# A change to a kernel

A Trainium2 kernel in raw Bass. Each change is traced through the code before it is run; then its result is given, and at the end why.

## The inputs

The reference program's inputs, by name, type and shape:

~~~text
x: float32 [64, 128, 512]
ctx_2048: float32 [64, 128, 512]
L0_attn_Wq: float32 [512, 512]
L0_attn_bq: float32 [512]
L0_attn_Wk: float32 [512, 512]
L0_attn_bk: float32 [512]
L0_attn_Wv: float32 [512, 512]
L0_attn_bv: float32 [512]
L0_attn_Wo: float32 [512, 512]
L0_attn_bo: float32 [512]
L0_xattn_Wi: float32 [1536, 16]
L0_xattn_bi: float32 [16]
L0_xattn_Wf: float32 [1536, 16]
L0_xattn_bf: float32 [16]
L0_xattn_ln_scale: float32 [512]
L0_ffn_select_weight: float32 [8, 512, 8]
L0_ffn_select_mean_diff: float32 [8, 512]
L0_ffn_imp_center: float32 [8]
L0_ffn_imp_slope: float32 [8]
L0_ffn_lora_update: float32 [8, 512, 8]
L0_ffn_lora_degen: float32 [8, 512, 8]
L0_ffn_bias_w: float32 [8, 512]
L0_ffn_debias_w: float32 [8, 512]
~~~

## The kernel

This version passes the check below. Parts that the changes do not touch are left out, as marked.

~~~python
from collections import namedtuple
from contextlib import ExitStack
import concourse.bass as bass
from concourse import mybir
ALU = mybir.AluOpType
ACT = mybir.ActivationFunctionType
AX_X = mybir.AxisListType.X
F32 = mybir.dt.float32
F32R = mybir.dt.float32r
BF16 = mybir.dt.bfloat16
P = 128
NT = 64
E = 512
CH = E // P
H = 16
D = E // H
HD = D + 1
G = 16
GW = 32 + H
TW = P + 4
NX = 8
NR = 8
NW = 2 * NX * NR + NX
NL = NX * NR + NX
LN_EPS = 1e-5
ML_EPS = 1e-6
LAGS = 6
PADS = 5
PEEL = 10
WARM = 62
class Tile:
    def __init__(self, k, regs=None, dma=None, u=None):
        self.k, self.regs, self.dma, self.u = k, regs, dma, u
    def older(self, n):
        return Tile(self.k - n, self.regs, self.dma, self.u)
    def parity(self):
        return self.k % 2
    def real(self):
        return self.regs is not None or 0 <= self.k < NT
    def index(self):
        return self.k if self.u is None else self.u * 2 + self.k
def upto(tile, back=0):
    if tile.regs is None:
        return min(max(tile.k + 1 - back, 0), NT)
    return tile.regs[tile.k + 1 - back]
def upto_quarter(tile, j):
    if tile.regs is None:
        return 4 * tile.k + j + 1
    return tile.regs[("quarter", 4 * tile.k + j + 1)]
def landed(tile, pieces):
    if tile.dma is None:
        return 16 * pieces * (tile.k // 2 + 1)
    return tile.dma[(pieces, tile.k // 2 + 1)]
def stored(tile):
    return 16 * tile.k if tile.dma is None else tile.dma[("out", tile.k)]
def bass_decoder(nc, x, ctx, wq, wk, wv, wo, bqkv, bo, rope, ident, mask_l, mask_r, head_rows,
                 w_gate, b_gate, ln_scale, w_expert, debias, degen, expert_rows, out):
    with ExitStack() as stack:
        def sb(name, shape, dt=F32):
            return stack.enter_context(nc.sbuf_tensor(name, shape, dt))
        def sem(name):
            return stack.enter_context(nc.semaphore(name))
# ... lines 63 to 71 left out
        pair_l = sb("pair_l", [P, P], BF16)
        pair_r = sb("pair_r", [P, P], BF16)
        wg_sb = sb("wg_sb", [P, 3, CH, GW])
        wg_ctx = sb("wg_ctx", [P, CH, GW])
        bg_sb = sb("bg_sb", [GW, 1])
        lns_sb = sb("lns_sb", [P, E])
        wx_sb = sb("wx_sb", [P, CH, NW])
        debias_sb = sb("debias_sb", [P, CH, NX])
        wx_prod = sb("wx_prod", [P, CH, NW])
        wx_shift = sb("wx_shift", [P, NW])
        degen_sb = sb("degen_sb", [NL, E])
        xrow_sb = sb("xrow_sb", [P, 3, NX])
        half_neg = sb("half_neg", [P, H])
        xb = [sb(f"xb{i}", [P, E]) for i in range(2)]
        xr = [sb(f"xr{i}", [P, E]) for i in range(2)]
        x_high = sb("x_high", [P, CH, P], F32R)
        x_low = sb("x_low", [P, CH, P], F32R)
        QT = sb("QT", [P, E])
        KT = sb("KT", [P, E])
        v_sb = sb("v_sb", [P, E])
        VG = sb("VG", [P, 4, CH, D])
        neg_max = sb("neg_max", [P, 4, 4])
        ex = sb("ex", [P, 4, 4, 32])
        PT = sb("PT", [P, 4, 4, 32])
        w_sum = sb("w_sum", [P, 4, 4])
        w_rec = sb("w_rec", [P, 4, 4])
        O_high = sb("O_high", [P, E], F32R)
        O_low = sb("O_low", [P, E], F32R)
        r1 = sb("r1", [P, E])
        st1 = sb("st1", [P, 6])
        mv1 = sb("mv1", [P, 2])
        ve1 = sb("ve1", [P, 1])
        rs1 = sb("rs1", [P, 1])
        x1 = [sb(f"x1_{i}", [P, E]) for i in range(2)]
        cb = [sb(f"cb{i}", [P, E]) for i in range(2)]
        c1 = [sb(f"c1_{i}", [P, H, D]) for i in range(2)]
        x1T = [sb(f"x1T{i}", [P, CH, P]) for i in range(2)]
        cT = [sb(f"cT{i}", [P, CH, P]) for i in range(2)]
        gs = sb("gs", [GW, P])
        g_abs = sb("g_abs", [GW, P])
        g_neg = sb("g_neg", [H, P])
        g_exp = sb("g_exp", [GW, P])
        g_ln = sb("g_ln", [H, P])
        Fs = sb("Fs", [H, P])
        M_row = sb("M_row", [H, P])
# ... lines 117 to 119 left out
        Dx = [sb(f"Dx{i}", [P, 4, CH, P]) for i in range(2)]
        v_dram = nc.dram_tensor("v_rows", (2, P, E), F32, kind="Internal").ap()
        m_dram = nc.dram_tensor("m_rows", (2, H, P), F32, kind="Internal").ap()
        HT = sb("HT", [P, CH, P])
        Hs = sb("Hs", [P, CH, TW])
        h_abs = sb("h_abs", [P, H])
        h_n1 = sb("h_n1", [P, H])
        h_n2 = sb("h_n2", [P, H])
        h_nn = sb("h_nn", [P, H])
        sq = sb("sq", [P, H, D])
        h_var = sb("h_var", [P, H])
        h_ve = sb("h_ve", [P, H])
        h_rs = sb("h_rs", [P, H])
        r2 = sb("r2", [P, E])
        st2 = sb("st2", [P, 6])
        mv2 = sb("mv2", [P, 2])
        ve2 = sb("ve2", [P, 1])
        rs2 = sb("rs2", [P, 1])
        x2 = [sb(f"x2_{i}", [P, E]) for i in range(2)]
        rs2sq = sb("rs2sq", [P, 1])
        x2sq = [sb(f"x2sq{i}", [P, 1]) for i in range(2)]
        x2T = sb("x2T", [P, CH, P])
        fz = sb("fz", [P, 2 * NX * NR])
        fz2 = sb("fz2", [P, NX, NR])
        f_sc = sb("f_sc", [P, NX])
        f_n1 = sb("f_n1", [P, NX])
        f_n2 = sb("f_n2", [P, NX])
        f_n3 = sb("f_n3", [P, NX])
        f_s = sb("f_s", [P, NX])
        f_u = sb("f_u", [P, NX])
        f_v = sb("f_v", [P, NX])
        f_e = sb("f_e", [P, NX])
        f_e1 = sb("f_e1", [P, NX])
        gate = sb("gate", [P, NX])
        g_max = sb("g_max", [P, 1])
        g_key = sb("g_key", [P, NX])
        g_kmax = sb("g_kmax", [P, 1])
        g_rest = [sb(f"g_rest{i}", [P, 1]) for i in range(2)]
        L = sb("L", [P, NL])
        LT = sb("LT", [NL, P])
        y3 = [sb(f"y3_{i}", [P, E]) for i in range(2)]
        st3 = sb("st3", [P, 6])
        mv3 = sb("mv3", [P, 2])
        ve3 = sb("ve3", [P, 1])
        rs3 = sb("rs3", [P, 1])
        nm3 = sb("nm3", [P, 1])
        yo = sb("yo", [P, E])
        quad = stack.enter_context(nc.psum_tensor("quad", [P, 4, 512], F32))
        bank = {i: stack.enter_context(nc.psum_tensor(f"bank{i}", [P, 512], F32)) for i in range(4, 8)}
        once = """const_in w_in bias_step prod_set shift_ps scale_set
            shift_set pads_set high_set low_set center_set mean_set""".split()
        each = """xT_ps xhigh_sb xlow_sb q_ps k_ps v_ps QT_sb KT_sb v_sb xres_sb
            S_ps max_sb sub_sb ex_sb sum_sb rec_sb exn_sb PT_sb
            O_ps Ohigh_sb Olow_sb proj_ps r1_sb st1_sb mv1_sb ve1_sb rs1_sb x1_sb
            x1T_ps x1T_sb cT_ps cT_sb c1_sb gate_ps gs_sb gsum_sb gabs_sb gexp_sb gln_sb
            Fs_sb a_sb M_sb FM_sb aT_ps acol_sb QK_ps HT_ps HT_sb H_ps Hs_sb sq_sb
            habs_sb hn1_sb hn2_sb hnn_sb hvar_sb hve_sb hrs_sb y1_sb y2_sb r2_sb
            st2_sb mv2_sb ve2_sb rs2_sb x2_sb rs2sq_sb
            x2T_ps x2T_sb F_ps fz_sb fz2_sb fn1_sb fn2_sb fn3_sb fs_sb fu_sb fv_sb fe_sb fe1_sb
            gate_sb gmax_sb gkey_sb gkmax_sb oh_sb L_sb LT_ps LT_sb Y_ps y3_sb st3_sb mv3_sb
            ve3_sb rs3_sb nm3_sb yo_sb""".split()
        four = "Dx_sb Dm_sb C_sb".split()
        two = "x_in c_in r_in mb_in v_in".split()
        semaphores = {n: sem(n) for n in once + each + ["y_out", "m_out", "v_out"]}
        semaphores |= {n: [sem(f"{n}{j}") for j in range(4)] for n in four}
        semaphores |= {n: [sem(f"{n}{j}") for j in range(2)] for n in two}
        s = namedtuple("Semaphores", semaphores)(**semaphores)
        w_in = [[Dx[0][:, i].rearrange("p c n -> p (c n)") for i in range(CH)],
                [Dx[1][:, i].rearrange("p c n -> p (c n)") for i in range(CH)],
                [Mb[0][:, 4 * c:4 * c + 4, :].rearrange("p g n -> p (g n)") for c in range(CH)],
                [Mb[1][:, 4 * c:4 * c + 4, :].rearrange("p g n -> p (g n)") for c in range(CH)]]
        bias_in = [t[0:1, :] for t in (y3[0], y3[1], yo)]
        bias_rest = [t[0:1, :] for t in (x1[0], x1[1], x2[0])]
# ... lines 193 to 199 left out
        CONST_IN = 16 * len(consts)
        def flat(t):
            return t[:].rearrange("p w v n -> p (w v n)")
        def chunks(t):
            return t[:].rearrange("p c n -> p (c n)")
        def edge(eng, t, *pairs):
            if t.regs is None:
                for semaphore, back in pairs:
                    eng.wait_ge(semaphore, upto(t, back))
        def steps(eng, step, stop=NT):
            for k in range(PEEL):
                step(Tile(k))
            with eng.Fori(PEEL // 2, stop // 2) as u:
                regs = {k: eng.snap(u * 2 + k) for k in range(-LAGS - 2, 3)}
                dma = {(n, k): eng.snap(u * (16 * n) + 16 * n * k) for n in (1, 4) for k in range(-1, 2)}
                dma |= {("out", k): eng.snap(u * 32 + 16 * k) for k in range(-LAGS, 3)}
                for k in range(2):
                    step(Tile(k, regs, dma, u))
            for k in range(stop, NT + LAGS):
                step(Tile(k))
# ... lines 220 to 222 left out
        def _(sp):
            sp.wait_ge(s.center_set, 1)
            for dst, src in consts:
                sp.dma_start(dst, src).then_inc(s.const_in, 16)
            def load_x(t):
                for w in range(4):
                    rows = xb[t.parity()][32 * w:32 * w + 32, :]
                    sp.dma_start(rows, x_v[t.index(), w]).then_inc(
                        s.x_in[t.parity()], 16)
            def load_res(t):
                sp.dma_start(xr[t.parity()][:], x[t.index()]).then_inc(s.r_in[t.parity()], 16)
            def load_ctx(t):
                sp.dma_start(cb[t.parity()][:], ctx[t.index()]).then_inc(s.c_in[t.parity()], 16)
            def store(t):
                sp.wait_ge(s.yo_sb, upto(t))
                sp.dma_start(out[t.index()], yo[:]).then_inc(s.y_out, 16)
            def spread_M(t):
                sp.wait_ge(s.M_sb, upto(t))
                edge(sp, t, (s.Dx_sb[3], 2))
                sp.dma_start(m_dram[t.parity()], M_row[:]).then_inc(s.m_out, 16)
                sp.wait_ge(s.m_out, stored(t.older(-1)))
                sp.dma_start(Mb[t.parity()][:], m_dram[t.parity()].unsqueeze(0).broadcast_to([P, H, P])).then_inc(
                    s.mb_in[t.parity()], 16)
            def store_v(t):
                sp.wait_ge(s.v_sb, upto(t))
                sp.dma_start(v_dram[t.parity()], v_sb[:]).then_inc(s.v_out, 16)
            def load_VG(t):
                sp.wait_ge(s.v_out, stored(t.older(-1)))
                sp.wait_ge(s.O_ps, upto(t, 1))
                source = v_dram[t.parity()].rearrange("(u m) (h d) -> (m h) u d", m=8, d=D)
                sp.dma_start(VG[:].rearrange("p w c d -> p (w c) d"), source).then_inc(s.v_in[t.parity()], 16)
            load_x(Tile(0))
            load_res(Tile(0))
            load_ctx(Tile(0))
            for n, w in enumerate((wq, wk, wv, wo)):
                for c in range(CH):
                    sp.dma_start(w_in[n][c], w[c * P:(c + 1) * P]).then_inc(s.w_in, 16)
            load_x(Tile(1))
            def step(a):
                n2, n1, c, f = a.older(-2), a.older(-1), a.older(1), a.older(6)
                if n2.real():
                    sp.wait_ge(s.xT_ps, upto(n2, 2))
                    load_x(n2)
                if a.real():
                    store_v(a)
                if n1.real():
                    sp.wait_ge(s.r1_sb, upto(n1, 2))
                    load_res(n1)
                if f.real():
                    store(f)
                if a.real():
                    load_VG(a)
                if c.real():
                    spread_M(c)
                if n1.real():
                    sp.wait_ge(s.c1_sb, upto(n1, 2))
                    load_ctx(n1)
            steps(sp, step, NT - 2)
            sp.wait_ge(s.y_out, 16 * NT)
        @block.tensor
        def _(pe):
            mm = nc.tensor.matmul
            def transposes(dst, src):
                for c in range(CH):
                    last = nc.tensor.transpose(dst[:, c * P:(c + 1) * P], src[:, c * P:(c + 1) * P], id_sb[:])
                return last
            def bias(b, n):
                mm(bank[b][:], ones_bf[:], bias3[:, n * E:(n + 1) * E], start=True, stop=False)
            def product(b, high, low, n, first):
                for c in range(CH):
                    mm(bank[b][:], high[:, c, :], w_high[n][:, c, :], start=first and c == 0, stop=False)
                    mm(bank[b][:], high[:, c, :], w_low[n][:, c, :], start=False, stop=False)
                for c in range(CH):
                    last = mm(bank[b][:], low[:, c, :], w_high[n][:, c, :], start=False, stop=c == CH - 1)
                return last
            def p_xT(t):
                pe.wait_ge(s.x_in[t.parity()], landed(t, 4))
                if t.regs is not None or t.k >= 1:
                    pe.wait_ge(s.x1T_sb, upto(t, 2))
                edge(pe, t, (s.r1_sb, 2), (s.cT_sb, 2))
                transposes(bank[5], xb[t.parity()]).then_inc(s.xT_ps, 1)
            def p_q(t):
                if t.k == 0 and t.regs is None:
                    pe.wait_ge(s.low_set, 4)
                pe.wait_ge(s.xlow_sb, upto(t))
                edge(pe, t, (s.xhigh_sb, 0), (s.QT_sb, 1), (s.fn1_sb, 5))
                bias(4, 0)
                product(4, x_high, x_low, 0, False).then_inc(s.q_ps, 1)
            def p_k(t):
                pe.wait_ge(s.x2T_sb, upto(t, 4))
                edge(pe, t, (s.xhigh_sb, 0), (s.xlow_sb, 0), (s.Hs_sb, 3), (s.y3_sb, 6), (s.LT_sb, 6))
                bias(6, 1)
                product(6, x_high, x_low, 1, False).then_inc(s.k_ps, 1)
            def p_v(t):
                pe.wait_ge(s.acol_sb, upto(t, 2))
                edge(pe, t, (s.xhigh_sb, 0), (s.xlow_sb, 0))
                bias(7, 2)
                product(7, x_high, x_low, 2, False).then_inc(s.v_ps, 1)
            def a_S(t):
                for j in range(4):
                    pe.wait_ge(s.C_sb[j], upto(t, 2))
                edge(pe, t, (s.QT_sb, 0), (s.KT_sb, 0), (s.Ohigh_sb, 1), (s.Olow_sb, 1))
                for w in range(4):
                    rows = slice(32 * w, 32 * w + 32)
# ... lines 327 to 335 left out
            def a_O(t):
                pe.wait_ge(s.pads_set, PADS)
                pe.wait_ge(s.PT_sb, upto(t))
                pe.wait_ge(s.v_in[t.parity()], landed(t, 1))
                edge(pe, t, (s.Hs_sb, 2), (s.sub_sb, 0), *[(s.C_sb[j], 2) for j in range(4)])
                for v in range(4):
                    for w in range(4):
                        for c in range(4):
                            rows = slice(32 * c, 32 * c + 32)
                            last = mm(quad[32 * w:32 * w + 32, c, 32 * v:32 * v + 32], VG[rows, w, v, :],
                                      PT[rows, w, v, :], start=True, stop=True, skip_group_check=True,
                                      tile_position=(32 * c, 32 * w))
                last.then_inc(s.O_ps, 1)
            def a_proj(t):
                pe.wait_ge(s.Olow_sb, upto(t))
                edge(pe, t, (s.Ohigh_sb, 0), (s.cT_sb, 0), (s.xlow_sb, -1), (s.x1T_sb, 1))
                high = O_high[:].rearrange("p (c n) -> p c n", n=P)
                low = O_low[:].rearrange("p (c n) -> p c n", n=P)
                product(5, high, low, 3, True).then_inc(s.proj_ps, 1)
            def m_cT(t):
                pe.wait_ge(s.c_in[t.parity()], landed(t, 1))
                edge(pe, t, (s.xlow_sb, 0), (s.r1_sb, 1), (s.x1T_sb, 1))
                transposes(bank[5], cb[t.parity()]).then_inc(s.cT_ps, 1)
            def m_x1T(t):
                pe.wait_ge(s.x1_sb, upto(t))
                edge(pe, t, (s.cT_sb, 0), (s.xlow_sb, -1), (s.r1_sb, 0))
                transposes(bank[5], x1[t.parity()]).then_inc(s.x1T_ps, 1)
            def m_gate(t):
                pe.wait_ge(s.v_sb, upto(t, -1))
                pe.wait_ge(s.x1T_sb, upto(t))
                edge(pe, t, (s.cT_sb, 0), (s.acol_sb, 1), (s.Hs_sb, 2))
                for n in range(CH):
                    mm(bank[7][0:GW, 0:P], wg_sb[:, 0, n, :], x1T[t.parity()][:, n, :], start=(n == 0),
                       stop=(n == CH - 1), skip_group_check=True, tile_position=(0, 0))
                    last = mm(bank[7][64:64 + GW, 0:P], wg_ctx[:, n, :], cT[t.parity()][:, n, :], start=(n == 0),
                              stop=(n == CH - 1), skip_group_check=True, tile_position=(0, 64))
                last.then_inc(s.gate_ps, 1)
            def m_aT(t):
                pe.wait_ge(s.pads_set, PADS)
                pe.wait_ge(s.FM_sb, upto(t))
                pe.wait_ge(s.HT_sb, upto(t, 1))
                edge(pe, t, (s.gsum_sb, 0), (s.a_sb, 0), (s.HT_sb, 1))
                nc.tensor.transpose(bank[7][:, 0:GW], gs[:], id_sb[0:GW, 0:GW]).then_inc(s.aT_ps, 1)
            def m_QK(t):
                for j in range(3):
                    pe.wait_ge(s.Dm_sb[j], upto(t))
                edge(pe, t, (s.x1T_sb, 0), (s.cT_sb, 0), (s.sub_sb, -1), (s.Ohigh_sb, -1), (s.Olow_sb, -1))
                for n in range(CH):
                    for j in range(4):
                        rows = slice(32 * j, 32 * j + 32)
                        last = mm(quad[:, j, n * P:(n + 1) * P], cT[t.parity()][rows, n, :], x1T[t.parity()][rows, n, :],
                                  start=True, stop=True)
                last.then_inc(s.QK_ps, 1)
            def m_HT(t):
                pe.wait_ge(s.c1_sb, upto(t))
                for j in range(4):
                    pe.wait_ge(s.C_sb[j], upto(t))
                pe.wait_ge(s.gsum_sb, upto(t, -1))
                edge(pe, t, (s.Hs_sb, 1), (s.acol_sb, 0))
                for n in range(CH):
                    for j in range(4):
                        last = mm(bank[7][32 * j:32 * j + 32, n * P:(n + 1) * P], c1[t.parity()][:, 4 * n + j, :],
                                  Dx[t.parity()][:, j, n, :], start=True, stop=True, skip_group_check=True,
                                  tile_position=(0, 32 * j))
                last.then_inc(s.HT_ps, 1)
            def m_H(t):
                pe.wait_ge(s.HT_sb, upto(t))
                pe.wait_ge(s.sub_sb, upto(t, -2))
                edge(pe, t, (s.Hs_sb, 1))
                for n in range(CH):
                    last = mm(quad[:, n, P:P + TW], HT[:, n, :], head_t[:], start=True, stop=True, skip_group_check=True)
                last.then_inc(s.H_ps, 1)
            def x_x2T(t):
                pe.wait_ge(s.x2_sb, upto(t))
                edge(pe, t, (s.Hs_sb, -1), (s.y3_sb, 2), (s.KT_sb, -3), (s.LT_sb, 2))
                transposes(bank[6], x2[t.parity()]).then_inc(s.x2T_ps, 1)
            def x_F(t):
                pe.wait_ge(s.x2T_sb, upto(t))
                pe.wait_ge(s.QT_sb, upto(t, -4))
                edge(pe, t, (s.KT_sb, -4))
                for c in range(CH):
                    last = mm(bank[4][:, 0:NW], x2T[:, c, :], wx_sb[:, c, :], start=(c == 0), stop=(c == CH - 1))
                last.then_inc(s.F_ps, 1)
            def x_LT(t):
                pe.wait_ge(s.L_sb, upto(t))
                pe.wait_ge(s.KT_sb, upto(t, -5))
                edge(pe, t, (s.Hs_sb, -2), (s.y3_sb, 1), (s.x2T_sb, -1))
                nc.tensor.transpose(bank[6][0:NL, 0:P], L[:], id_sb[:]).then_inc(s.LT_ps, 1)
            def x_Y(t):
                pe.wait_ge(s.LT_sb, upto(t))
                pe.wait_ge(s.Hs_sb, upto(t, -3))
                edge(pe, t, (s.x2T_sb, -1), (s.KT_sb, -5))
                mm(bank[6][:], LT[:], degen_sb[:], start=True, stop=True).then_inc(s.Y_ps, 1)
            pe.wait_ge(s.const_in, CONST_IN)
            pe.wait_ge(s.prod_set, 3)
            pe.wait_ge(s.pads_set, PADS)
            for _ in range(WARM):
                mm(bank[5][:, 0:P], ones_bf[:], ones_bf[:], start=True, stop=True)
# ... lines 434 to 481 left out
        def _(act):
            go = nc.scalar.activation
            def p_xT(t):
                act.wait_ge(s.xT_ps, upto(t))
                edge(act, t, (s.q_ps, 1), (s.k_ps, 1), (s.v_ps, 1))
                go(chunks(x_high), bank[5][:], ACT.Copy).then_inc(s.xhigh_sb, 1)
            def p_v(t):
                act.wait_ge(s.v_ps, upto(t))
                if t.regs is not None or t.k >= 1:
                    act.wait_ge(s.v_out, stored(t))
                go(v_sb[:], bank[7][:], ACT.Copy).then_inc(s.v_sb, 1)
            def a_exp(t):
                act.wait_ge(s.sub_sb, upto(t))
                edge(act, t, (s.sum_sb, 1), (s.PT_sb, 1))
                go(flat(ex), flat(ex), ACT.Exp).then_inc(s.ex_sb, 1)
            def a_O(t):
                act.wait_ge(s.O_ps, upto(t))
                edge(act, t, (s.proj_ps, 1))
                go(O_high[:].rearrange("p (g c n) -> p c g n", c=4, n=2),
                   quad[:, :, 0:P].rearrange("p c (g n) -> p c g n", n=2), ACT.Copy).then_inc(s.Ohigh_sb, 1)
            def m_cT(t):
                act.wait_ge(s.cT_ps, upto(t))
                edge(act, t, (s.gate_ps, 2), (s.QK_ps, 2))
                go(chunks(cT[t.parity()]), bank[5][:], ACT.Copy).then_inc(s.cT_sb, 1)
            def m_HT(t):
                act.wait_ge(s.HT_ps, upto(t))
                edge(act, t, (s.H_ps, 1))
                go(chunks(HT), bank[7][:], ACT.Copy).then_inc(s.HT_sb, 1)
            def m_x1T(t):
                act.wait_ge(s.x1T_ps, upto(t))
                edge(act, t, (s.gate_ps, 2), (s.QK_ps, 2))
                go(chunks(x1T[t.parity()]), bank[5][:], ACT.Copy).then_inc(s.x1T_sb, 1)
            def m_gs(t):
                act.wait_ge(s.gate_ps, upto(t))
                edge(act, t, (s.aT_ps, 1))
                go(gs[:], bank[7][0:GW, 0:P], ACT.Identity, bias=bg_sb[:]).then_inc(s.gs_sb, 1)
            def m_softplus(t):
                act.wait_ge(s.gsum_sb, upto(t))
                go(g_abs[32:GW, :], gs[32:GW, :], ACT.Abs).then_inc(s.gabs_sb, 1)
                act.wait_ge(s.gabs_sb, upto(t))
                go(g_exp[32:GW, :], g_abs[32:GW, :], ACT.Exp, scale=-1.0).then_inc(s.gexp_sb, 1)
                edge(act, t, (s.Fs_sb, 1))
                go(g_neg[:], gs[32:GW, :], ACT.Relu, scale=-1.0)
                act.wait_ge(s.gexp_sb, upto(t))
                go(g_ln[:], g_exp[32:GW, :], ACT.Ln, bias=1.0).then_inc(s.gln_sb, 1)
            def m_acol(t):
                act.wait_ge(s.aT_ps, upto(t))
                edge(act, t, (s.hn1_sb, 2), (s.c1_sb, 2))
                go(a_col[t.parity()][:], bank[7][:, 0:GW], ACT.Copy)
                go(eFM[t.parity()][:], bank[7][:, 32:32 + H], ACT.Exp, scale=-1.0).then_inc(s.acol_sb, 1)
            def m_Dx(t, j):
                if j == 2:
                    act.wait_ge(s.mb_in[t.parity()], landed(t, 1))
                    act.wait_ge(s.acol_sb, upto(t))
                    act.wait_ge(s.HT_ps, upto(t, 2))
                for n in range(CH):
                    h = 4 * n + j
                    last = go(Dx[t.parity()][:, j, n, :], Mb[t.parity()][:, h, :], ACT.Exp,
                              bias=a_col[t.parity()][:, h:h + 1], scale=-1.0)
                last.then_inc(s.Dx_sb[j], 1)
            def m_Hs(t):
                act.wait_ge(s.H_ps, upto(t))
                edge(act, t, (s.hn1_sb, 1), (s.y1_sb, 1))
                go(Hs[:], quad[:, :, P:P + TW], ACT.Copy).then_inc(s.Hs_sb, 1)
            def r_abs(t):
                act.wait_ge(s.Hs_sb, upto(t))
                edge(act, t, (s.hn1_sb, 1))
                go(h_abs[:].rearrange("p (c j) -> p c j", j=4), Hs[:, :, P:TW], ACT.Abs).then_inc(s.habs_sb, 1)
            def r_sq(t):
                act.wait_ge(s.Hs_sb, upto(t))
                edge(act, t, (s.hvar_sb, 1))
                go(sq[:].rearrange("p (c j) d -> p c (j d)", j=4), Hs[:, :, 0:P], ACT.Square, scale=float(D) ** -0.5).then_inc(s.sq_sb, 1)
            def x_x2T(t):
                act.wait_ge(s.x2T_ps, upto(t))
                edge(act, t, (s.F_ps, 1))
                go(chunks(x2T), bank[6][:], ACT.Copy).then_inc(s.x2T_sb, 1)
            def x_exp(t):
                act.wait_ge(s.fv_sb, upto(t))
                edge(act, t, (s.fe1_sb, 1))
                go(f_e[:], f_v[:], ACT.Exp, scale=-1.0).then_inc(s.fe_sb, 1)
            def x_LT(t):
                act.wait_ge(s.LT_ps, upto(t))
                edge(act, t, (s.Y_ps, 1))
                go(LT[:], bank[6][0:NL, 0:P], ACT.Copy).then_inc(s.LT_sb, 1)
            def x_yo(t):
                act.wait_ge(s.nm3_sb, upto(t))
                if t.regs is not None or t.k >= 1:
                    act.wait_ge(s.y_out, stored(t))
                go(yo[:], y3[t.parity()][:], ACT.Identity, bias=nm3[:], scale=rs3[:]).then_inc(s.yo_sb, 1)
            nc.scalar.preload_act_table_set("natural_log_exp_and_others")
            act.wait_ge(s.const_in, CONST_IN)
            act.wait_ge(s.w_in, 16 * 4 * CH)
            act.wait_ge(s.scale_set, 1)
            for n in range(4):
                for c in range(CH):
                    last = go(w_high[n][:, c, :], w_in[n][c], ACT.Copy)
                last.then_inc(s.high_set, 1)
            act.wait_ge(s.low_set, 4)
            act.wait_ge(s.pads_set, PADS)
            def step(a):
                b, c, d, e, f, g = [a.older(n) for n in range(1, 7)]
                if a.real():
                    p_xT(a)
                if c.real():
                    m_gs(c)
                    m_softplus(c)
                if g.real():
                    x_LT(g)
                if d.real():
                    m_HT(d)
                if b.real():
                    a_exp(b)
                if d.real():
                    m_Hs(d)
                if b.real():
                    m_cT(b)
                if d.real():
                    r_abs(d)
                    r_sq(d)
                if f.real():
                    x_exp(f)
                if c.real():
                    m_acol(c)
                if b.real():
                    a_O(b)
                if c.real():
                    m_Dx(c, 2)
                    m_Dx(c, 0)
                    m_Dx(c, 1)
                if e.real():
                    x_x2T(e)
                if a.real():
                    p_v(a)
                if c.real():
                    m_Dx(c, 3)
                if g.real():
                    x_yo(g)
                if b.real():
                    m_x1T(b)
            steps(act, step)
        @block.gpsimd
        def _(pool):
            tt = nc.gpsimd.tensor_tensor
            def p_xres(t):
                pool.wait_ge(s.r_in[t.parity()], landed(t, 1))
                pool.wait_ge(s.r1_sb, upto(t, 2))
                tt(xr[t.parity()][:], xr[t.parity()][:], bo_sb[:], ALU.add).then_inc(s.xres_sb, 1)
            def a_scale(t):
                pool.wait_ge(s.rec_sb, upto(t))
                tt(ex[:], ex[:], w_rec[:].unsqueeze(3).broadcast_to([P, 4, 4, 32]), ALU.mult).then_inc(s.exn_sb, 1)
            def m_mask(t, j):
                pool.wait_ge(s.pads_set, PADS)
                pool.wait_ge(s.Dx_sb[j], upto(t))
                nc.gpsimd.affine_select(Dx[t.parity()][:, j], Dx[t.parity()][:, j], compare_op=ALU.is_ge, fill=0.0, base=0,
                                        pattern=[[0, CH], [1, P]],
                                        channel_multiplier=-1).then_inc(s.Dm_sb[j], 1)
            def m_c1(t):
                pool.wait_ge(s.acol_sb, upto(t))
                pool.wait_ge(s.c_in[t.parity()], landed(t, 1))
                pool.wait_ge(s.HT_ps, upto(t, 2))
                tt(c1[t.parity()][:, :, 0:D - 1], cb[t.parity()][:].rearrange("p (h d) -> p h d", d=D)[:, :, 0:D - 1],
                   a_col[t.parity()][:, 16:16 + H].unsqueeze(2).broadcast_to([P, H, D - 1]),
                   ALU.subtract).then_inc(s.c1_sb, 1)
            def r_pow(t):
                pool.wait_ge(s.hve_sb, upto(t))
                edge(pool, t, (s.y1_sb, 1))
                tt(h_rs[:], h_ve[:], half_neg[:], ALU.pow).then_inc(s.hrs_sb, 1)
            def r_y2(t):
                pool.wait_ge(s.y1_sb, upto(t))
                tt(r2[:], r2[:], lns_sb[:], ALU.mult).then_inc(s.y2_sb, 1)
            def r_r2(t):
                pool.wait_ge(s.y2_sb, upto(t))
                pool.wait_ge(s.x1_sb, upto(t, -1))
                tt(r2[:], r2[:], x1[t.parity()][:], ALU.add).then_inc(s.r2_sb, 1)
            def rsqrt(t, ve, rs, ve_sem, rs_sem, used):
                pool.wait_ge(ve_sem, upto(t))
                edge(pool, t, (used, 1))
                tt(rs[:], ve[:], half_neg[:, 0:1], ALU.pow).then_inc(rs_sem, 1)
            def r_nn(t):
                pool.wait_ge(s.pads_set, PADS)
                pool.wait_ge(s.hn1_sb, upto(t))
                nc.gpsimd.tensor_scalar(h_n2[:], h_n1[:], ML_EPS, 1e18, ALU.add, ALU.min).then_inc(s.hn2_sb, 1)
                pool.wait_ge(s.hn2_sb, upto(t))
                edge(pool, t, (s.hve_sb, 1))
                tt(h_nn[:], h_n2[:], h_n2[:], ALU.mult).then_inc(s.hnn_sb, 1)
            def x_score(t):
                pool.wait_ge(s.fn3_sb, upto(t))
                tt(f_s[:], f_sc[:], f_n3[:], ALU.mult).then_inc(s.fs_sb, 1)
                pool.wait_ge(s.fs_sb, upto(t))
                tt(f_u[:], f_s[:], xrow_sb[:, 0, :], ALU.subtract).then_inc(s.fu_sb, 1)
                pool.wait_ge(s.fu_sb, upto(t))
                edge(pool, t, (s.fe_sb, 1))
                tt(f_v[:], f_u[:], xrow_sb[:, 1, :], ALU.mult).then_inc(s.fv_sb, 1)
            def x_nm(t):
                edge(pool, t, (s.yo_sb, 1))
                pool.wait_ge(s.pads_set, PADS)
                pool.wait_ge(s.rs3_sb, upto(t))
                nc.gpsimd.tensor_scalar(nm3[:], mv3[:, 0:1], rs3[:], -1.0, ALU.mult, ALU.mult).then_inc(s.nm3_sb, 1)
            pool.wait_ge(s.const_in, CONST_IN)
            nc.gpsimd.memset(half_neg[:], -0.5).then_inc(s.pads_set, 1)
            for i in range(2):
                last = nc.gpsimd.memset(c1[i][:], 1.0)
            last.then_inc(s.pads_set, 1)
            tt(wg_ctx[:], wg_sb[:, 1], wg_sb[:, 2], ALU.add).then_inc(s.mean_set, 1)
            for j in range(4):
                pool.wait_ge(s.mean_set, 1 + j)
                place = wg_ctx[32 * j:32 * j + 32].rearrange("p c n -> p (c n)")[:, 16 + j:CH * GW:GW + 4]
                nc.gpsimd.memset(place, 1.0 / D).then_inc(s.mean_set, 1)
            pool.wait_ge(s.mean_set, 5)
            pool.wait_ge(s.pads_set, PADS)
            pool.wait_ge(s.high_set, 4)
            for c in range(CH):
                last = tt(w_low[3][:, c, :], w_in[3][c], w_high[3][:, c, :], ALU.subtract)
            last.then_inc(s.low_set, 1)
            def step(a):
                b, c, d, e, f = [a.older(n) for n in range(1, 6)]
                if d.real():
                    r_r2(d)
                if c.real():
                    m_mask(c, 0)
                    m_mask(c, 1)
                if b.real():
                    rsqrt(b, ve1, rs1, s.ve1_sb, s.rs1_sb, s.x1_sb)
                if c.real():
                    m_mask(c, 3)
                if a.real():
                    p_xres(a)
                    a_scale(a)
                if d.real():
                    rsqrt(d, ve2, rs2, s.ve2_sb, s.rs2_sb, s.x2_sb)
                if e.real():
                    x_score(e)
                if c.real():
                    r_nn(c)
                if b.real():
                    m_c1(b)
                if c.real():
                    r_pow(c)
                if f.real():
                    rsqrt(f, ve3, rs3, s.ve3_sb, s.rs3_sb, s.yo_sb)
                    x_nm(f)
                if c.real():
                    r_y2(c)
                if b.real():
                    m_mask(b, 2)
            steps(pool, step)
        @block.vector
        def _(dve):
            tt = nc.vector.tensor_tensor
            ts = nc.vector.tensor_scalar
            stt = nc.vector.scalar_tensor_tensor
            red = nc.vector.tensor_reduce
            def turn(dst, b, order):
                return nc.vector.transpose(dst[:].rearrange(order + " -> p h g n", h=H, n=2), bank[b][:])
            def p_QT(t):
                dve.wait_ge(s.q_ps, upto(t))
                edge(dve, t, (s.S_ps, 1))
                turn(QT, 4, "p (g h n)").then_inc(s.QT_sb, 1)
            def p_KT(t):
                dve.wait_ge(s.k_ps, upto(t))
                edge(dve, t, (s.S_ps, 1))
                turn(KT, 6, "p (g n h)").then_inc(s.KT_sb, 1)
            def p_low(t):
                dve.wait_ge(s.xhigh_sb, upto(t))
                edge(dve, t, (s.q_ps, 1), (s.k_ps, 1), (s.v_ps, 1))
                tt(chunks(x_low), bank[5][:], chunks(x_high), ALU.subtract).then_inc(s.xlow_sb, 1)
            scores = quad[:, :, 0:P].rearrange("p w (v n) -> p w v n", n=32)
            def a_max(t):
                dve.wait_ge(s.S_ps, upto(t))
                red(neg_max[:], scores, AX_X, ALU.max, negate=True).then_inc(s.max_sb, 1)
            def a_sub(t):
                dve.wait_ge(s.max_sb, upto(t))
                edge(dve, t, (s.PT_sb, 1))
                tt(ex[:], scores, neg_max[:].unsqueeze(3).broadcast_to([P, 4, 4, 32]), ALU.add).then_inc(s.sub_sb, 1)
            def a_sum(t):
                dve.wait_ge(s.ex_sb, upto(t))
                red(w_sum[:], ex[:], AX_X, ALU.add).then_inc(s.sum_sb, 1)
            def a_rec(t):
                dve.wait_ge(s.sum_sb, upto(t))
                edge(dve, t, (s.exn_sb, 1))
                nc.vector.reciprocal(w_rec[:], w_sum[:]).then_inc(s.rec_sb, 1)
            def a_PT(t):
                dve.wait_ge(s.exn_sb, upto(t))
                edge(dve, t, (s.O_ps, 1))
                nc.vector.transpose(flat(PT), flat(ex)).then_inc(s.PT_sb, 1)
            def a_low(t):
                dve.wait_ge(s.Ohigh_sb, upto(t))
                edge(dve, t, (s.proj_ps, 1))
                tt(O_low[:].rearrange("p (g c n) -> p c g n", c=4, n=2),
                   quad[:, :, 0:P].rearrange("p c (g n) -> p c g n", n=2),
                   O_high[:].rearrange("p (g c n) -> p c g n", c=4, n=2), ALU.subtract).then_inc(s.Olow_sb, 1)
            def norm_stats(t, r, st, mv, ve, st_sem, mv_sem, ve_sem):
                edge(dve, t, (ve_sem, 1))
                nc.vector.bn_stats(st[:], r[:]).then_inc(st_sem, 1)
                dve.wait_ge(s.pads_set, PADS)
                dve.wait_ge(st_sem, upto(t))
                nc.vector.bn_aggr(mv[:], st[:]).then_inc(mv_sem, 1)
                dve.wait_ge(mv_sem, upto(t))
                ts(ve[:], mv[:, 1:2], LN_EPS, None, ALU.add).then_inc(ve_sem, 1)
            def a_r1(t):
                dve.wait_ge(s.proj_ps, upto(t))
                dve.wait_ge(s.xres_sb, upto(t))
                tt(r1[:], bank[5][:], xr[t.parity()][:], ALU.add).then_inc(s.r1_sb, 1)
            def a_stats(t):
                dve.wait_ge(s.r1_sb, upto(t))
                edge(dve, t, (s.rs1_sb, 1))
                norm_stats(t, r1, st1, mv1, ve1, s.st1_sb, s.mv1_sb, s.ve1_sb)
            def a_x1(t):
                dve.wait_ge(s.rs1_sb, upto(t))
                edge(dve, t, (s.r2_sb, 2), (s.x1T_ps, 2))
                ts(x1[t.parity()][:], r1[:], mv1[:, 0:1], rs1[:], ALU.subtract, ALU.mult).then_inc(s.x1_sb, 1)
            def m_gsum(t):
                dve.wait_ge(s.gs_sb, upto(t))
                tt(gs[:], bank[7][64:64 + GW, 0:P], gs[:], ALU.add).then_inc(s.gsum_sb, 1)
            def m_scan(t):
                dve.wait_ge(s.gln_sb, upto(t))
                nc.vector.tensor_tensor_scan(Fs[:], g_neg[:], g_ln[:], 0.0, ALU.add,
                                             ALU.add).then_inc(s.Fs_sb, 1)
                dve.wait_ge(s.Fs_sb, upto(t))
                tt(gs[0:H, :], gs[0:H, :], Fs[:], ALU.add).then_inc(s.a_sb, 1)
                dve.wait_ge(s.a_sb, upto(t))
                if t.regs is not None or t.k >= 1:
# ... lines 804 to 808 left out
            def m_C(t, j):
                dve.wait_ge(s.QK_ps, upto(t))
                dve.wait_ge(s.Dm_sb[j], upto(t))
                stt(out=Dx[t.parity()][:, j], in0=quad[:, j, :].rearrange("p (c n) -> p c n", n=P),
                    scalar=float(D) ** -0.5, in1=Dx[t.parity()][:, j], op0=ALU.mult, op1=ALU.mult).then_inc(s.C_sb[j], 1)
            def r_norm(t):
                dve.wait_ge(s.habs_sb, upto(t))
                dve.wait_ge(s.acol_sb, upto(t))
                edge(dve, t, (s.hn2_sb, 1))
                tt(h_n1[:], h_abs[:], eFM[t.parity()][:], ALU.max).then_inc(s.hn1_sb, 1)
            def quads(t):
                return t[:].rearrange("p (c j) -> p c j", j=4)
            def r_var(t):
                dve.wait_ge(s.sq_sb, upto(t))
                red(h_var[:], sq[:], AX_X, ALU.add).then_inc(s.hvar_sb, 1)
                dve.wait_ge(s.hvar_sb, upto(t))
                dve.wait_ge(s.hnn_sb, upto(t))
                edge(dve, t, (s.hrs_sb, 1))
                stt(out=h_ve[:], in0=h_nn[:], scalar=ML_EPS, in1=h_var[:], op0=ALU.mult, op1=ALU.add).then_inc(s.hve_sb, 1)
            def r_y(t):
                dve.wait_ge(s.hrs_sb, upto(t))
                dve.wait_ge(s.x2_sb, upto(t, 1))
                tt(r2[:].rearrange("p (c j d) -> p c j d", j=4, d=D),
                   Hs[:, :, 0:P].rearrange("p c (j d) -> p c j d", d=D),
                   quads(h_rs).unsqueeze(3).broadcast_to([P, CH, 4, D]), ALU.mult).then_inc(s.y1_sb, 1)
            def r_stats(t):
                dve.wait_ge(s.r2_sb, upto(t))
                edge(dve, t, (s.rs2_sb, 1))
                norm_stats(t, r2, st2, mv2, ve2, s.st2_sb, s.mv2_sb, s.ve2_sb)
            def r_x2(t):
                dve.wait_ge(s.rs2_sb, upto(t))
                tt(rs2sq[:], rs2[:], rs2[:], ALU.mult).then_inc(s.rs2sq_sb, 1)
                dve.wait_ge(s.y3_sb, upto(t, 2))
                edge(dve, t, (s.x2T_ps, 2))
                ts(x2[t.parity()][:], r2[:], mv2[:, 0:1], rs2[:], ALU.subtract, ALU.mult)
                dve.wait_ge(s.rs2sq_sb, upto(t))
                ts(x2sq[t.parity()][:], mv2[:, 1:2], rs2sq[:], float(E), ALU.mult, ALU.mult).then_inc(s.x2_sb, 1)
            nw = NX * NR
            def x_shift(t):
                dve.wait_ge(s.F_ps, upto(t))
                edge(dve, t, (s.L_sb, 1), (s.fn2_sb, 1))
                tt(fz[:], bank[4][:, 0:2 * nw], wx_shift[:, 0:2 * nw], ALU.subtract).then_inc(s.fz_sb, 1)
                stt(out=f_n1[:], in0=bank[4][:, 2 * nw:NW], scalar=-2.0, in1=wx_shift[:, 2 * nw:NW],
                    op0=ALU.mult, op1=ALU.add).then_inc(s.fn1_sb, 1)
            def x_choose(t):
                dve.wait_ge(s.fz_sb, upto(t))
                tt(fz2[:], fz[:, 0:nw].rearrange("p (n r) -> p n r", r=NR),
                   fz[:, 0:nw].rearrange("p (n r) -> p n r", r=NR), ALU.mult).then_inc(s.fz2_sb, 1)
                dve.wait_ge(s.fn1_sb, upto(t))
                dve.wait_ge(s.x2_sb, upto(t))
                ts(f_n2[:], f_n1[:], x2sq[t.parity()][:], None, ALU.add).then_inc(s.fn2_sb, 1)
                dve.wait_ge(s.fz2_sb, upto(t))
                red(f_sc[:], fz2[:], AX_X, ALU.add)
                dve.wait_ge(s.fn2_sb, upto(t))
                nc.vector.reciprocal(f_n3[:], f_n2[:]).then_inc(s.fn3_sb, 1)
            def x_gate(t):
                dve.wait_ge(s.fe_sb, upto(t))
                ts(f_e1[:], f_e[:], 1.0, None, ALU.add).then_inc(s.fe1_sb, 1)
                dve.wait_ge(s.fe1_sb, upto(t))
# ... lines 868 to 884 left out
            def x_y3(t):
                dve.wait_ge(s.Y_ps, upto(t))
                dve.wait_ge(s.x2_sb, upto(t))
                edge(dve, t, (s.yo_sb, 2))
                stt(out=y3[t.parity()][:], in0=x2[t.parity()][:], scalar=g_rest[t.parity()][:], in1=bank[6][:],
                    op0=ALU.mult, op1=ALU.add).then_inc(s.y3_sb, 1)
            def x_stats(t):
                dve.wait_ge(s.y3_sb, upto(t))
                edge(dve, t, (s.rs3_sb, 1))
                norm_stats(t, y3[t.parity()], st3, mv3, ve3, s.st3_sb, s.mv3_sb, s.ve3_sb)
            nc.vector.memset(bg_sb[:], 0.0).then_inc(s.center_set, 1)
            nc.vector.memset(bias3[:], 0.0)
            nc.vector.memset(ones_f[:], 1.0).then_inc(s.pads_set, 1)
            nc.vector.memset(ones_bf[:], 1.0).then_inc(s.pads_set, 1)
            nc.vector.memset(pair_l[:], 0.0).then_inc(s.center_set, 1)
            nc.vector.memset(pair_r[:], 0.0).then_inc(s.center_set, 1)
            nc.vector.memset(head_t[:], 0.0).then_inc(s.center_set, 1)
            dve.wait_ge(s.center_set, 4)
            def pairs(t, rows, n):
                if t is pair_l:
                    return t[rows, :].rearrange("p (g h n) -> p g h n", h=H, n=2)[:, :, :, n]
                return t[rows, :].rearrange("p (g n h) -> p g n h", h=H, n=2)[:, :, n, :]
# ... lines 907 to 921 left out
            nc.vector.tensor_copy(head_t[:, P:TW], id_sb[:, D - 1:P:D])
            tt(head_t[:, 0:P], head_t[:, 0:P], id_sb[:], ALU.add).then_inc(s.pads_set, 1)
            dve.wait_ge(s.w_in, 16 * 4 * CH)
            for c in range(CH):
# ... lines 926 to 1007 left out
def kernel(**inputs):
# ... lines 1009 to 1018 left out
    cos2, sin2 = np.concatenate([cos, cos], 1), np.concatenate([-sin, sin], 1)
    scale = D ** -0.5
    rope = np.stack([cos2 * scale, sin2 * scale, cos2, sin2], 1).astype(np.float32)
    row_i, col_i = np.arange(P) % 8, np.arange(4 * P) % 8
    mask_l, mask_r = np.zeros((P, P)), np.zeros((P, 4 * P))
# ... lines 1024 to 1030 left out
    def flat(a):
        return a.transpose(1, 0, 2).reshape(E, NX * NR)
    def gate_rows(a_i, a_f):
        rows = np.zeros((GW, a_i.shape[1]), a_i.dtype)
        rows[0:H], rows[32:GW] = a_i, a_f
        return rows
# ... lines 1037 to 1057 left out
    for name, a in arrays.items():
        a = np.ascontiguousarray(a)
        ins[f"in_{name}"] = a
        args[name] = nc.dram_tensor(f"in_{name}", a.shape, mybir.dt.from_np(a.dtype), kind="ExternalInput").ap()
    out = nc.dram_tensor("out_dram", (NT, P, E), F32, kind="ExternalOutput").ap()
# ... lines 1063 to 1065 left out
~~~

## The check

Each version is built for the chip and then run in the instruction-level simulator with its race detector on. The run must end, and the outputs must be finite and agree with the reference within bounds. A version can fail by a data race, a semaphore race, a deadlock, NaN or inf, wrong values, a read of memory that it has not written, or a refusal by the build. The simulator fills memory that was never written with NaN and refuses most reads of bytes that still belong to an earlier tile.

## Change 1, to the kernel above

~~~diff
--- before.py
+++ after.py
@@ -25,7 +25,7 @@
 LN_EPS = 1e-5
 ML_EPS = 1e-6
 LAGS = 6
-PADS = 5
+PADS = 4
 PEEL = 10
 WARM = 62
 class Tile:
@@ -81,7 +81,6 @@
         wx_shift = sb("wx_shift", [P, NW])
         degen_sb = sb("degen_sb", [NL, E])
         xrow_sb = sb("xrow_sb", [P, 3, NX])
-        half_neg = sb("half_neg", [P, H])
         xb = [sb(f"xb{i}", [P, E]) for i in range(2)]
         xr = [sb(f"xr{i}", [P, E]) for i in range(2)]
         x_high = sb("x_high", [P, CH, P], F32R)
@@ -101,6 +100,7 @@
         st1 = sb("st1", [P, 6])
         mv1 = sb("mv1", [P, 2])
         ve1 = sb("ve1", [P, 1])
+        ln1 = sb("ln1", [P, 1])
         rs1 = sb("rs1", [P, 1])
         x1 = [sb(f"x1_{i}", [P, E]) for i in range(2)]
         cb = [sb(f"cb{i}", [P, E]) for i in range(2)]
@@ -129,11 +129,13 @@
         sq = sb("sq", [P, H, D])
         h_var = sb("h_var", [P, H])
         h_ve = sb("h_ve", [P, H])
+        h_ln = sb("h_ln", [P, H])
         h_rs = sb("h_rs", [P, H])
         r2 = sb("r2", [P, E])
         st2 = sb("st2", [P, 6])
         mv2 = sb("mv2", [P, 2])
         ve2 = sb("ve2", [P, 1])
+        ln2 = sb("ln2", [P, 1])
         rs2 = sb("rs2", [P, 1])
         x2 = [sb(f"x2_{i}", [P, E]) for i in range(2)]
         rs2sq = sb("rs2sq", [P, 1])
@@ -161,6 +163,7 @@
         st3 = sb("st3", [P, 6])
         mv3 = sb("mv3", [P, 2])
         ve3 = sb("ve3", [P, 1])
+        ln3 = sb("ln3", [P, 1])
         rs3 = sb("rs3", [P, 1])
         nm3 = sb("nm3", [P, 1])
         yo = sb("yo", [P, E])
@@ -170,14 +173,14 @@
             shift_set pads_set high_set low_set center_set mean_set""".split()
         each = """xT_ps xhigh_sb xlow_sb q_ps k_ps v_ps QT_sb KT_sb v_sb xres_sb
             S_ps max_sb sub_sb ex_sb sum_sb rec_sb exn_sb PT_sb
-            O_ps Ohigh_sb Olow_sb proj_ps r1_sb st1_sb mv1_sb ve1_sb rs1_sb x1_sb
+            O_ps Ohigh_sb Olow_sb proj_ps r1_sb st1_sb mv1_sb ve1_sb ln1_sb rs1_sb x1_sb
             x1T_ps x1T_sb cT_ps cT_sb c1_sb gate_ps gs_sb gsum_sb gabs_sb gexp_sb gln_sb
             Fs_sb a_sb M_sb FM_sb aT_ps acol_sb QK_ps HT_ps HT_sb H_ps Hs_sb sq_sb
-            habs_sb hn1_sb hn2_sb hnn_sb hvar_sb hve_sb hrs_sb y1_sb y2_sb r2_sb
-            st2_sb mv2_sb ve2_sb rs2_sb x2_sb rs2sq_sb
+            habs_sb hn1_sb hn2_sb hnn_sb hvar_sb hve_sb hln_sb hrs_sb y1_sb y2_sb r2_sb
+            st2_sb mv2_sb ve2_sb ln2_sb rs2_sb x2_sb rs2sq_sb
             x2T_ps x2T_sb F_ps fz_sb fz2_sb fn1_sb fn2_sb fn3_sb fs_sb fu_sb fv_sb fe_sb fe1_sb
             gate_sb gmax_sb gkey_sb gkmax_sb oh_sb L_sb LT_ps LT_sb Y_ps y3_sb st3_sb mv3_sb
-            ve3_sb rs3_sb nm3_sb yo_sb""".split()
+            ve3_sb ln3_sb rs3_sb nm3_sb yo_sb""".split()
         four = "Dx_sb Dm_sb C_sb".split()
         two = "x_in c_in r_in mb_in v_in".split()
         semaphores = {n: sem(n) for n in once + each + ["y_out", "m_out", "v_out"]}
@@ -377,8 +380,6 @@
                 edge(pe, t, (s.gsum_sb, 0), (s.a_sb, 0), (s.HT_sb, 1))
                 nc.tensor.transpose(bank[7][:, 0:GW], gs[:], id_sb[0:GW, 0:GW]).then_inc(s.aT_ps, 1)
             def m_QK(t):
-                for j in range(3):
-                    pe.wait_ge(s.Dm_sb[j], upto(t))
                 edge(pe, t, (s.x1T_sb, 0), (s.cT_sb, 0), (s.sub_sb, -1), (s.Ohigh_sb, -1), (s.Olow_sb, -1))
                 for n in range(CH):
                     for j in range(4):
@@ -568,6 +569,20 @@
                 if t.regs is not None or t.k >= 1:
                     act.wait_ge(s.y_out, stored(t))
                 go(yo[:], y3[t.parity()][:], ACT.Identity, bias=nm3[:], scale=rs3[:]).then_inc(s.yo_sb, 1)
+            def rsqrt(t, ve, ln, rs, ve_sem, ln_sem, rs_sem, used):
+                act.wait_ge(ve_sem, upto(t))
+                go(ln[:], ve[:], ACT.Ln).then_inc(ln_sem, 1)
+                act.wait_ge(ln_sem, upto(t))
+                edge(act, t, (used, 1))
+                go(rs[:], ln[:], ACT.Exp, scale=-0.5).then_inc(rs_sem, 1)
+            def n_1(t):
+                rsqrt(t, ve1, ln1, rs1, s.ve1_sb, s.ln1_sb, s.rs1_sb, s.x1_sb)
+            def n_h(t):
+                rsqrt(t, h_ve, h_ln, h_rs, s.hve_sb, s.hln_sb, s.hrs_sb, s.y1_sb)
+            def n_2(t):
+                rsqrt(t, ve2, ln2, rs2, s.ve2_sb, s.ln2_sb, s.rs2_sb, s.x2_sb)
+            def n_3(t):
+                rsqrt(t, ve3, ln3, rs3, s.ve3_sb, s.ln3_sb, s.rs3_sb, s.yo_sb)
             nc.scalar.preload_act_table_set("natural_log_exp_and_others")
             act.wait_ge(s.const_in, CONST_IN)
             act.wait_ge(s.w_in, 16 * 4 * CH)
@@ -591,6 +606,8 @@
                     m_HT(d)
                 if b.real():
                     a_exp(b)
+                if e.real():
+                    n_2(e)
                 if d.real():
                     m_Hs(d)
                 if b.real():
@@ -606,10 +623,15 @@
                     a_O(b)
                 if c.real():
                     m_Dx(c, 2)
+                if d.real():
+                    n_h(d)
+                if c.real():
                     m_Dx(c, 0)
                     m_Dx(c, 1)
                 if e.real():
                     x_x2T(e)
+                if g.real():
+                    n_3(g)
                 if a.real():
                     p_v(a)
                 if c.real():
@@ -617,6 +639,7 @@
                 if g.real():
                     x_yo(g)
                 if b.real():
+                    n_1(b)
                     m_x1T(b)
             steps(act, step)
         @block.gpsimd
@@ -642,10 +665,6 @@
                 tt(c1[t.parity()][:, :, 0:D - 1], cb[t.parity()][:].rearrange("p (h d) -> p h d", d=D)[:, :, 0:D - 1],
                    a_col[t.parity()][:, 16:16 + H].unsqueeze(2).broadcast_to([P, H, D - 1]),
                    ALU.subtract).then_inc(s.c1_sb, 1)
-            def r_pow(t):
-                pool.wait_ge(s.hve_sb, upto(t))
-                edge(pool, t, (s.y1_sb, 1))
-                tt(h_rs[:], h_ve[:], half_neg[:], ALU.pow).then_inc(s.hrs_sb, 1)
             def r_y2(t):
                 pool.wait_ge(s.y1_sb, upto(t))
                 tt(r2[:], r2[:], lns_sb[:], ALU.mult).then_inc(s.y2_sb, 1)
@@ -653,10 +672,6 @@
                 pool.wait_ge(s.y2_sb, upto(t))
                 pool.wait_ge(s.x1_sb, upto(t, -1))
                 tt(r2[:], r2[:], x1[t.parity()][:], ALU.add).then_inc(s.r2_sb, 1)
-            def rsqrt(t, ve, rs, ve_sem, rs_sem, used):
-                pool.wait_ge(ve_sem, upto(t))
-                edge(pool, t, (used, 1))
-                tt(rs[:], ve[:], half_neg[:, 0:1], ALU.pow).then_inc(rs_sem, 1)
             def r_nn(t):
                 pool.wait_ge(s.pads_set, PADS)
                 pool.wait_ge(s.hn1_sb, upto(t))
@@ -666,11 +681,11 @@
                 tt(h_nn[:], h_n2[:], h_n2[:], ALU.mult).then_inc(s.hnn_sb, 1)
             def x_score(t):
                 pool.wait_ge(s.fn3_sb, upto(t))
+                pool.wait_ge(s.fe_sb, upto(t, 1))
                 tt(f_s[:], f_sc[:], f_n3[:], ALU.mult).then_inc(s.fs_sb, 1)
                 pool.wait_ge(s.fs_sb, upto(t))
                 tt(f_u[:], f_s[:], xrow_sb[:, 0, :], ALU.subtract).then_inc(s.fu_sb, 1)
                 pool.wait_ge(s.fu_sb, upto(t))
-                edge(pool, t, (s.fe_sb, 1))
                 tt(f_v[:], f_u[:], xrow_sb[:, 1, :], ALU.mult).then_inc(s.fv_sb, 1)
             def x_nm(t):
                 edge(pool, t, (s.yo_sb, 1))
@@ -678,7 +693,6 @@
                 pool.wait_ge(s.rs3_sb, upto(t))
                 nc.gpsimd.tensor_scalar(nm3[:], mv3[:, 0:1], rs3[:], -1.0, ALU.mult, ALU.mult).then_inc(s.nm3_sb, 1)
             pool.wait_ge(s.const_in, CONST_IN)
-            nc.gpsimd.memset(half_neg[:], -0.5).then_inc(s.pads_set, 1)
             for i in range(2):
                 last = nc.gpsimd.memset(c1[i][:], 1.0)
             last.then_inc(s.pads_set, 1)
@@ -700,30 +714,22 @@
                 if c.real():
                     m_mask(c, 0)
                     m_mask(c, 1)
-                if b.real():
-                    rsqrt(b, ve1, rs1, s.ve1_sb, s.rs1_sb, s.x1_sb)
-                if c.real():
                     m_mask(c, 3)
                 if a.real():
                     p_xres(a)
                     a_scale(a)
-                if d.real():
-                    rsqrt(d, ve2, rs2, s.ve2_sb, s.rs2_sb, s.x2_sb)
                 if e.real():
                     x_score(e)
                 if c.real():
                     r_nn(c)
                 if b.real():
                     m_c1(b)
-                if c.real():
-                    r_pow(c)
+                if b.real():
+                    m_mask(b, 2)
+                if c.real():
+                    r_y2(c)
                 if f.real():
-                    rsqrt(f, ve3, rs3, s.ve3_sb, s.rs3_sb, s.yo_sb)
                     x_nm(f)
-                if c.real():
-                    r_y2(c)
-                if b.real():
-                    m_mask(b, 2)
             steps(pool, step)
         @block.vector
         def _(dve):
@@ -788,7 +794,8 @@
                 norm_stats(t, r1, st1, mv1, ve1, s.st1_sb, s.mv1_sb, s.ve1_sb)
             def a_x1(t):
                 dve.wait_ge(s.rs1_sb, upto(t))
-                edge(dve, t, (s.r2_sb, 2), (s.x1T_ps, 2))
+                dve.wait_ge(s.r2_sb, upto(t, 2))
+                edge(dve, t, (s.x1T_ps, 2))
                 ts(x1[t.parity()][:], r1[:], mv1[:, 0:1], rs1[:], ALU.subtract, ALU.mult).then_inc(s.x1_sb, 1)
             def m_gsum(t):
                 dve.wait_ge(s.gs_sb, upto(t))
~~~

### Trace

1. Hunks, in order.
- `PADS` 5 to 4; `half_neg` dropped.
- Added: `ln1`, `ln2`, `ln3` [128,1], `h_ln` [128,16], and four semaphores.
- PE `m_QK` loses its waits on `Dm_sb[0..2]`.
- ACT gains `rsqrt` (Ln, then Exp with scale -0.5), called by `n_1`, `n_h`, `n_2`, `n_3`, placed in its `step`.
- Pool loses `r_pow`, `rsqrt` and the memset of `half_neg`. `x_score` gets a firm `fe_sb` wait. `m_mask(b, 2)` now precedes `r_y2` and `x_nm`.
- DVE `a_x1` turns its `r2_sb` edge into a firm wait.

2. Does `pads_set` reach 4? Printed increments: `ones_f`, `ones_bf`, the `head_t` add, and Pool's `c1` memset. That is 4, and it was 5 with `half_neg`. No printed use of `half_neg` remains. The count agrees.

3. Semaphores: `each` held 96 names and now holds 100. With 12 once, 3 outputs, 12 for `four` and 10 for `two`, the total is 137. The data in the SBUF tensors grows by 76 - 64 = 12 bytes per partition, too little to sum.

4. Operands. ACT reads and writes SBUF fp32; Ln and Exp are both in the preloaded `natural_log_exp_and_others`, which the Trainium skill lists as holding both, so no table switch is needed. Arguments are positive: variance plus 1e-5, and `ML_EPS*h_nn + h_var`, where `h_nn` is at least 1e-12. `h_nn` is at most 1e36, so `h_ve` from that term is at most about 1e30, with ln near 69. An fp32 rounding there costs a few 1e-6 relative, so wrong values are not indicated.

5. Read after write inside ACT: Exp reads `ln` behind `act.wait_ge(ln_sem, upto(t))`. `x_yo` reads `rs3` written by ACT: it waits `nm3_sb`, and `x_nm` waits `rs3_sb`. Ordered in full.

6. Overwrites in the loop, where `edge` emits nothing. Take ACT step a=20, so b=19, c=18, d=17, e=16, f=15, g=14.
- `rs1(19)` over the read by `x1(18)`: ACT's `m_x1T(18)` in step 19 waited `x1T_ps`, behind `x1_sb`.
- `rs2(16)` over `x2(15)`: `x_x2T(15)` in step 19 covers it.
- `rs3(14)` over `x_nm(13)`: `x_yo(13)` waited `nm3_sb`.
- `h_rs(17)` over `y1(16)`: `n_2(16)`, earlier in the step, needs `ve2(16)`, from `r2(16)`, from `y2(16)`, from `y1(16)`.
- `ve1`, `ve2` and `h_ve`: DVE consumed the previous `rs`, which follows the Ln read. `ve3(14)` follows `LT_sb(14)`, which ACT issues after `x_yo(13)`.
- `ln` buffers: writer and reader are both ACT; for `ln1`, `ln2` and `h_ln`, DVE consumed the result before the next `ve`, and for `ln3`, `x_yo(13)` waited `nm3_sb`, which `x_nm(13)` raises behind its wait for `rs3_sb`.

7. Pool order lost to DVE. Old `rs1(19)` came from Pool step 20, after `r_r2(17)`, and so told DVE that Pool step 19 was finished. The new `dve.wait_ge(s.r2_sb, upto(t, 2))` waits for that same `r2(17)`. Only the fact that masks (18,0) and (18,1) are done is missing, and `m_C` waits `Dm_sb[j]` itself. The overwrite of `x1[parity]` against `r_r2` is closed by this line. `f_v` against `x_exp` of the previous tile is closed by the firm `fe_sb` wait. `nm3` against `yo(13)`: `rs3(14)` follows `x_yo(13)` on ACT, and that activation must have read `nm3` before the later result exists under FIFO.

8. `m_QK` without `Dm_sb`. It writes all four quad banks. Earlier readers: scores (`sub`), O (`Ohigh`, `Olow`), `Hs`, and C of the previous tile. `a_proj(19)` waits `Olow_sb(19)` firmly; `Olow` waits `Ohigh(19)`, which ACT issues after `m_Hs(17)`. Tile 19's `sub` precedes `PT` and O. C(17) is in `a_S(19)`: `upto(t, 2)`. So QK(18) is covered if it follows `proj(19)`, as its edge `(s.Olow_sb, -1)` implies; the PE step is left out. Its operands: `m_gate` waits `x1T_sb`, and `cT` precedes `x1T` on ACT. `Dx` is not read by `m_QK`; `m_HT` waits `C_sb`, hence the masks. No PSUM conflict appears.

9. ACT overwriting `cT[parity]` needs QK of two tiles back: `m_HT(17)` waits `HT_ps(17)`, which PE completes after QK(17), before `m_cT(19)`. That holds without the `Dm` waits.

10. Deadlock, the larger question, since ACT now blocks on DVE in four more places. DVE `a_x1(19)` waits `n_1(19)`, which follows ACT's whole step 20 up to `x_yo(14)`. Could DVE do one of its prerequisites only after `a_x1(19)`? The old chain put `rs1(19)` after Pool step 19, which contained `x_nm(14)` (so `x_stats(14)`), `r_y2(17)` (so `r_y(17)`, and by its `x2_sb, upto(t, 1)` also `x2(16)`), and `x_score(15)`. All of those were therefore already before `a_x1(19)` on DVE. `p_low(20)` precedes `r1(19)` by `proj`'s edge `(s.xlow_sb, -1)`.

11. `n_h(17)` before `Dx(18,0)`: needs `hve(17)`, from `hnn(17)` in Pool step 19. Pool reaches that with `ex(19)`, `Dx(17,3)`, `fn3(15)` and `fe(14)`, all earlier on ACT or fed by DVE. The old Pool order already made `y1(17)` precede masks (18,0) and (18,1), so DVE's C(18) could not stand in front of it. `x_nm(14)` in Pool needs `n_3(14)`; Pool's `y2(17)` and `mask(18,2)` now stand before it, and ACT has issued `Dx(18,2)` and `n_h(17)` before `n_3(14)`. No cycle.

12. `n_2(16)` before `m_Hs(17)`: needs `r2(16)`, at the head of Pool step 19, behind step 18, whose ACT inputs are from step 19 or before. A cycle would arise, for example, if DVE put `r_norm(17)` before `r_stats(16)`. That order is left out, as is whether PE's `p_v(20)` precedes `m_x1T(19)`. The printed lines show no cycle.

13. Ends. The first trips use `Tile` without regs, so all edges are emitted; `n_2` of tile 0 first runs in ACT step 4, `n_3` in step 6. The tail runs to `NT + LAGS`, so `n_3(63)` runs at step 69. `upto` clamps at 64. The register keys used, -5 to 2, lie in the snapped range.

14. Weighing: overwrites, transitive order and counts close. The riskiest new access is `a_x1` writing `x1[parity]` against Pool's `r_r2`, closed by `dve.wait_ge(s.r2_sb, upto(t, 2))`. The remaining doubt is a deadlock through the unseen DVE or PE order around `n_2` and `n_1`. The forecast is a pass.

Verdict before the run: it passes the check (chance of passing: 77 in 100).

### Result

The version passed the check.

## Why change 1 passed

A near version failed with a data race:

~~~text
RaceCondition: Single-core race (core 0)
WRITE(x1_1) without proper synchronization with prior op READ(x1_1) which is Pool instruction #133, but this WRITE is only synchronized with Pool instructions through #132.
Prior Instruction I-6133 :  PL TensorTensor wait:S[x1_sb]>=R[Pool_tmp_6130] out=[dt.float32@r2_set:[[512, 128], [1, 512]]] in=[dt.float32@r2_set:[[512, 128], [1, 512]], dt.float32@x1_1_set:[[512, 128], [1, 512]]] op=AluOpType.add  update:S[r2_sb]++1
[cut]
~~~

From that version to this one:

~~~diff
--- before.py
+++ after.py
@@ -795,5 +795,6 @@
             def a_x1(t):
                 dve.wait_ge(s.rs1_sb, upto(t))
-                edge(dve, t, (s.r2_sb, 2), (s.x1T_ps, 2))
+                dve.wait_ge(s.r2_sb, upto(t, 2))
+                edge(dve, t, (s.x1T_ps, 2))
                 ts(x1[t.parity()][:], r1[:], mv1[:, 0:1], rs1[:], ALU.subtract, ALU.mult).then_inc(s.x1_sb, 1)
             def m_gsum(t):
~~~

The place most likely to break is `a_x1`, which writes `x1[t.parity()]` while Pool's `r_r2` may still be reading that buffer for the tile two back. `edge` emits waits only when `t.regs is None`, so in the `Fori` body it does nothing. In the kernel before the change, `rs1(19)` was computed on Pool after `r_r2(17)` in the same step, so `rs1_sb` also ordered that read. With `n_1` on ACT, `rs1_sb` no longer carries that order.

The near version kept `edge(dve, t, (s.r2_sb, 2), (s.x1T_ps, 2))`. Its message names a write of `x1_1` against a Pool `add` that reads `x1_1` and updates `r2_sb`, which is `r_r2`. The register wait in the message agrees with the loop body. Order reached only #132, one short of #133. That fits: `x_yo(14)` waits `nm3_sb` before `n_1(19)`, and `x_nm(14)` is the last Pool instruction before `r_r2(17)`. The printed Pool code counts about 130 instructions up to the first trip of the loop, so the reported pair is likely `r_r2(7)` as #133 and `x_nm(4)` as #132, which stand in the same relation.

`dve.wait_ge(s.r2_sb, upto(t, 2))` makes the order explicit: for tile 19 it waits for 18 increments, through tile 17. The deciding rule, from the code, is that an `edge` is no wait inside the loop. The race report confirms it. The result is the simulator's; this version on a chip is not run.

The trace in hindsight. The forecast was right. Step 7 decided it: it found that the old Pool order of `rs1` after `r_r2` was gone, and closed the gap with the firm `r2_sb` wait, the very line by which the near version differs. The recounts agree: four `pads_set` increments, 137 semaphores, 12 bytes more of tensor data, and the trip numbers. Steps 8, 10 and 12 rested partly on the left-out step order of PE and DVE; the pass settles their doubts about a PSUM conflict at `m_QK` and a deadlock around `n_1` and `n_2`, for the simulator only.

To carry over. When a producer moves to another engine, list the earlier instructions of its old queue that its semaphore also vouched for, and check that each overwrite which relied on them has a wait that is really emitted inside the loop.
